# A change to a kernel

A Trainium2 kernel in Tile for eight cores. Each change is traced through the code before it is run; then its result is given, and at the end why.

## The inputs

From the reference program:

~~~python
kernel_name = 'mk_prb_d1_jaxref_r2_cb913a'
_drawn_inputs = setup_float32
def setup_float32(seed: int=0):
    np.random.seed(seed)
    _w = jnp.asarray
    def _L0_attn_setup():
        import jax, jax.numpy as jnp
        import numpy as np
        D_EMB = 512
        D_ATTN = 512
        NUM_HEADS = 16
        HEAD_DIM = D_ATTN // NUM_HEADS
        SEQ = 1024
        BS = 2
        key = jax.random.key(0)
        ks = jax.random.split(key, 6)
        s = 1.0 / np.sqrt(D_EMB)
        return {'x': jax.random.normal(ks[0], (BS, SEQ, D_EMB), dtype=jnp.float32), 'W_q': jax.random.uniform(ks[1], (D_ATTN, D_EMB), jnp.float32, -s, s), 'W_k': jax.random.uniform(ks[2], (D_ATTN, D_EMB), jnp.float32, -s, s), 'W_v': jax.random.uniform(ks[3], (D_ATTN, D_EMB), jnp.float32, -s, s), 'W_o': jax.random.uniform(ks[4], (D_ATTN, D_ATTN), jnp.float32, -s, s), 'b_o': jax.random.uniform(ks[5], (D_ATTN,), jnp.float32, -s, s)}
    _L0_attn_in = _L0_attn_setup()
    def _L0_ffn_setup():
        import jax, jax.numpy as jnp
        import numpy as np
        DIM = 512
        def _reference_tuple_inner(x, W_r, W_k, W_v, mu_r, mu_k):
            B, T, C = x.shape
            x_prev = jnp.concatenate([jnp.zeros((B, 1, C), x.dtype), x[:, :-1, :]], axis=1)
            xr = mu_r * x + (1.0 - mu_r) * x_prev
            xk = mu_k * x + (1.0 - mu_k) * x_prev
            r = jax.nn.sigmoid(jnp.einsum('btc,dc->btd', xr, W_r))
            k = jnp.einsum('btc,dc->btd', xk, W_k)
            k_act = jnp.square(jax.nn.relu(k))
            out = r * jnp.einsum('btc,dc->btd', k_act, W_v)
            new_state = x[:, -1, :]
            return (out, new_state)
        key = jax.random.key(0)
        ks = jax.random.split(key, 6)
        B, T, C = (8, 1024, DIM)
        x = jax.random.normal(ks[0], (B, T, C), dtype=jnp.float32)
        s = 1.0 / np.sqrt(C)
        W_r = jax.random.uniform(ks[1], (C, C), jnp.float32, -s, s)
        W_k = jax.random.uniform(ks[2], (C, C), jnp.float32, -s, s)
        W_v = jax.random.uniform(ks[3], (C, C), jnp.float32, -s, s)
        mu_r = jax.random.uniform(ks[4], (C,), jnp.float32)
        mu_k = jax.random.uniform(ks[5], (C,), jnp.float32)
        return {'x': x, 'W_r': W_r, 'W_k': W_k, 'W_v': W_v, 'mu_r': mu_r, 'mu_k': mu_k}
    _L0_ffn_in = _L0_ffn_setup()
    _d = {'L0_attn_x': _L0_attn_in['x'], 'L0_attn_W_q': _L0_attn_in['W_q'], 'L0_attn_W_k': _L0_attn_in['W_k'], 'L0_attn_W_v': _L0_attn_in['W_v'], 'L0_attn_W_o': _L0_attn_in['W_o'], 'L0_attn_b_o': _L0_attn_in['b_o'], 'L0_ffn_W_r': _L0_ffn_in['W_r'], 'L0_ffn_W_k': _L0_ffn_in['W_k'], 'L0_ffn_W_v': _L0_ffn_in['W_v'], 'L0_ffn_mu_r': _L0_ffn_in['mu_r'], 'L0_ffn_mu_k': _L0_ffn_in['mu_k']}
    _x0 = _d['L0_attn_x']
    _d['L0_attn_x'] = jax.random.normal(jax.random.fold_in(jax.random.key(0), 1), (4, 2048, 512), dtype=_x0.dtype)
    del _x0
    return _d
def setup_float32(seed=0):
    import zlib
    import numpy as np
    out = dict(_drawn_inputs(seed))
    spreads = {}
    factors = {'L0_attn_W_q': 6.755, 'L0_attn_W_k': 6.449, 'L0_ffn_W_r': 3.158, 'L0_ffn_mu_r': 6.455}
    for name, (base, spread) in spreads.items():
        noise = np.random.default_rng([zlib.crc32(name.encode()), seed]).standard_normal(out[name].shape)
        drawn = base * np.exp(spread * noise) if base else spread * noise
        out[name] = jnp.asarray(drawn.astype(out[name].dtype))
    for name, factor in factors.items():
        out[name] = (out[name] * factor).astype(out[name].dtype)
    return out
def setup_inputs():
    return {k: jnp.asarray(v).astype(jnp.bfloat16) for k, v in setup_float32(0).items()}
~~~

## The kernel

This version passes the check below. Parts that the changes do not touch are left out, as marked.

~~~python
import types
import numpy as np
import ml_dtypes
import concourse.bass as bass
from concourse import mybir
from concourse.libnrt import PhysicalAddress, get_dma_mask_from_physical, logical_to_physical_core_id
from concourse.kernels.custom_comms.operand import DstId, remote_transfer
BF = mybir.dt.bfloat16
F32 = mybir.dt.float32
I32 = mybir.dt.int32
OP = mybir.AluOpType
ACTF = mybir.ActivationFunctionType
SCALE = float(1.0 / np.sqrt(32.0))
SHIFT = 45.0
def input_shard_spec():
    return {}
def bits(mask):
    return [e for e in range(16) if mask >> e & 1]
def exact_path(tc, ins, outs, ident_d):
    nc = tc.nc
    xf = ins["L0_attn_x"][:, :, :].rearrange("b t c -> (b t) c")
    of = outs[0][:, :, :].rearrange("b t c -> (b t) c")
    names = {"Q": "L0_attn_W_q", "K": "L0_attn_W_k", "V": "L0_attn_W_v", "O": "L0_attn_W_o", "r": "L0_ffn_W_r", "k": "L0_ffn_W_k", "v": "L0_ffn_W_v"}
    with tc.sbuf_pool(name="fb", bufs=1) as fb, tc.sbuf_pool(name="fw", bufs=2) as fw, tc.psum_pool(name="fs", bufs=1) as fs, tc.psum_pool(name="fm", bufs=2) as fm, tc.psum_pool(name="fc", bufs=2) as fc:
        ident = fb.tile([128, 128], BF, name="f_id")
        nc.sync.dma_start(out=ident[:], in_=ident_d[:, :])
        WT = {}
        for n in names:
            w = fw.tile([128, 4, 512], BF, name="f_w", tag="f_w")
            nc.sync.dma_start(out=w[:], in_=ins[names[n]][:, :].rearrange("(n p) c -> p n c", p=128))
            WT[n] = fb.tile([128, 4, 512], BF, name="f_wt" + n)
            for k in range(4):
                m = fm.tile([128, 512], BF, name="f_m", tag="f_m")
# ... lines 34 to 36 left out
        mask = fb.tile([128, 4096], BF, name="f_mask")
        nc.gpsimd.memset(mask[:], 0.0)
        nc.gpsimd.affine_select(mask[:], mask[:], [[-1, 4096]], OP.is_ge, -1e9, base=2048, channel_multiplier=1)
        bo = fb.tile([128, 512], BF, name="f_bo")
        nc.sync.dma_start(out=bo[:], in_=ins["L0_attn_b_o"][:].unsqueeze(0).to_broadcast([128, 512]))
        mu = fb.tile([128, 2, 4], BF, name="f_mu")
        for i, n in enumerate(["L0_ffn_mu_r", "L0_ffn_mu_k"]):
            nc.sync.dma_start(out=mu[:, i, :], in_=ins[n][:].rearrange("(n p) -> p n", p=128))
        om = fb.tile([128, 2, 4], F32, name="f_om")
        nc.vector.tensor_scalar(om[:], mu[:], -1.0, 1.0, OP.mult, OP.add)
        xnT = fb.tile([128, 4, 2049], BF, name="f_xnT")
        nc.gpsimd.memset(xnT[:, :, 0:1], 0.0)
        QK = [fb.tile([128, 4, 2048], BF, name=f"f_qk{i}") for i in range(2)]
        V = fb.tile([128, 16, 512], BF, name="f_V")
        with tc.For_i(0, 4, 1) as b:
            for t in range(16):
                x = fw.tile([128, 512], BF, name="f_x", tag="f_x")
                nc.sync.dma_start(out=x[:], in_=xf[bass.ds(b * 2048 + t * 128, 128), :])
                s6 = fw.tile([128, 6], F32, name="f_s6", tag="f_s6")
                mv = fw.tile([128, 2], F32, name="f_mv", tag="f_mv")
                nc.vector.bn_stats(s6[:], x[:])
                nc.vector.bn_aggr(mv[:], s6[:])
                y = fw.tile([128, 1], F32, name="f_y", tag="f_y")
                a = fw.tile([128, 1], F32, name="f_a", tag="f_a")
                v = fw.tile([128, 1], F32, name="f_v", tag="f_v")
# ... lines 62 to 68 left out
                xn = fw.tile([128, 512], BF, name="f_xn", tag="f_xn")
                nc.vector.tensor_scalar(xn[:], x[:], mv[:, 0:1], y[:, 0:1], OP.subtract, OP.mult)
                m = fm.tile([128, 4, 128], BF, name="f_m", tag="f_m")
# ... lines 72 to 74 left out
            for i, n in enumerate("QK"):
                for g in range(4):
                    for c in range(4):
                        m = fm.tile([128, 512], F32, name="f_m", tag="f_m")
# ... lines 79 to 81 left out
            for t in range(16):
                m = fm.tile([128, 512], F32, name="f_m", tag="f_m")
                for k in range(4):
                    nc.tensor.matmul(m[:], lhsT=xnT[:, k, 1 + t * 128:129 + t * 128], rhs=WT["V"][:, k, :], start=k == 0, stop=k == 3)
                nc.vector.tensor_copy(V[:, t, :], m[:])
            with tc.For_i(0, 16, 1) as qt:
                x = fw.tile([128, 512], BF, name="f_x", tag="f_x")
                nc.sync.dma_start(out=x[:], in_=xf[bass.ds(b * 2048 + qt * 128, 128), :])
                qs = fb.tile([128, 4, 128], BF, name="f_qs")
                nc.vector.tensor_copy(qs[:], QK[0][:, :, bass.ds(qt * 128, 128)])
                xs = fb.tile([128, 4, 129], BF, name="f_xs")
                nc.vector.tensor_copy(xs[:], xnT[:, :, bass.ds(qt * 128, 129)])
                mk = fb.tile([128, 2048], BF, name="f_mk")
                nc.vector.tensor_copy(mk[:], mask[:, bass.ds(2048 - qt * 128, 2048)])
                ctx = fb.tile([128, 512], BF, name="f_ctx")
                for h in range(16):
                    g, off = h // 4, 32 * (h % 4)
                    s = fs.tile([128, 2048], F32, name="f_s")
                    for c in range(4):
                        nc.tensor.matmul(s[:, c * 512:(c + 1) * 512], lhsT=qs[off:off + 32, g, :], rhs=QK[1][off:off + 32, g, c * 512:(c + 1) * 512], start=True, stop=True, tile_position=(off, 0))
                    sm = fb.tile([128, 2048], F32, name="f_sm", tag="f_sm")
                    nc.vector.tensor_tensor(sm[:], s[:], mk[:], OP.add)
                    mx = fw.tile([128, 1], F32, name="f_mx", tag="f_mx")
                    nc.vector.tensor_reduce(mx[:], sm[:], mybir.AxisListType.X, OP.max)
                    nc.vector.tensor_scalar(mx[:], mx[:], -SCALE, None, OP.mult)
                    P = fb.tile([128, 2048], BF, name="f_P", tag="f_P")
                    l = fw.tile([128, 1], F32, name="f_l", tag="f_l")
                    nc.scalar.activation(P[:], sm[:], ACTF.Exp, bias=mx[:, 0:1], scale=SCALE, accum_out=l[:])
                    nc.vector.reciprocal(l[:], l[:])
                    PT = fb.tile([128, 16, 128], BF, name="f_PT", tag="f_PT")
                    for j in range(4):
                        m = fm.tile([128, 4, 128], BF, name="f_m", tag="f_m")
# ... lines 114 to 116 left out
                    cc = fc.tile([128, 32], F32, name="f_c", tag="f_c")
# ... lines 118 to 120 left out
                d = fb.tile([128, 4, 128], BF, name="f_d")
                nc.vector.tensor_tensor(d[:], xs[:, :, 0:128], xs[:, :, 1:129], OP.subtract)
                xx = [fb.tile([128, 4, 128], BF, name=f"f_xx{i}") for i in range(2)]
# ... lines 124 to 126 left out
                m = fm.tile([128, 512], F32, name="f_m", tag="f_m")
                for k in range(4):
                    nc.tensor.matmul(m[:], lhsT=xx[0][:, k, :], rhs=WT["r"][:, k, :], start=k == 0, stop=k == 3)
                th = fb.tile([128, 512], F32, name="f_th")
                nc.scalar.activation(th[:], m[:], ACTF.Tanh, scale=0.5)
                ka = fb.tile([128, 4, 128], BF, name="f_ka")
                kr = fb.tile([128, 128], BF, name="f_kr")
                for a in range(4):
                    m = fm.tile([128, 128], F32, name="f_m", tag="f_m")
# ... lines 136 to 139 left out
                m = fm.tile([128, 512], F32, name="f_m", tag="f_m")
# ... lines 141 to 145 left out
                m = fm.tile([128, 4, 128], BF, name="f_m", tag="f_m")
                for k in range(4):
                    nc.tensor.transpose(m[:, k, :], ctx[:, k * 128:(k + 1) * 128], ident[:])
                ct = fb.tile([128, 4, 128], BF, name="f_ct")
                nc.vector.tensor_copy(ct[:], m[:])
                m = fm.tile([128, 512], F32, name="f_m", tag="f_m")
                for k in range(4):
                    nc.tensor.matmul(m[:], lhsT=ct[:, k, :], rhs=WT["O"][:, k, :], start=k == 0, stop=k == 3)
                o = fw.tile([128, 512], BF, name="f_o", tag="f_o")
                nc.vector.tensor_tensor(o[:], th[:], m[:], OP.add)
                nc.sync.dma_start(out=of[bass.ds(b * 2048 + qt * 128, 128), :], in_=o[:])
def kernel(tc, ins, outs):
    nc = tc.nc
    x, out = ins["L0_attn_x"], outs[0]
    xf = x[:, :, :].rearrange("b t c -> (b t) c")
    of = out[:, :, :].rearrange("b t c -> (b t) c")
    pid = nc.sync.partition_id()
    b0 = (pid // 2) * 2048
    half = pid % 2
    ident_d = nc.inline_tensor(np.eye(128, dtype=ml_dtypes.bfloat16), name="ident_d")
    km = np.zeros((128, 2), np.float32)
    for p in range(128):
        km[p, (p // 32) % 2] = 1.0
    km_d = nc.inline_tensor(km, name="km_d")
    mm = np.zeros((128, 512), np.float32)
    for p in range(128):
        mm[p, 384 + p + 1:] = -1e9
    mm_d = nc.inline_tensor(mm, name="mm_d")
    tm = np.where(np.arange(128)[:, None] > np.arange(128)[None, :], -1e9, 0.0).astype(ml_dtypes.bfloat16)
    hm = np.zeros((128, 2, 2, 128), ml_dtypes.bfloat16)
    for r in range(128):
        for z in range(2):
            hm[r, 0, z, z * 64 + r % 64] = 1.0
            hm[r, 1, z, :] = tm[z * 64 + r % 64]
    hm_d = nc.inline_tensor(hm, name="hm_d")
    blocks = [(512, 512), (1024, 512), (0, 512), (1536, 256), (1792, 256)]
    import contextlib
    keep = contextlib.ExitStack()
    okp = keep.enter_context(tc.sbuf_pool(name="okp", bufs=1))
    ok = okp.tile([128, 1], I32, name="ok")
    with contextlib.ExitStack() as st:
        sb = st.enter_context(tc.sbuf_pool(name="sb", bufs=1))
        wk = st.enter_context(tc.sbuf_pool(name="wk", bufs=2))
        pp = st.enter_context(tc.sbuf_pool(name="pp", bufs=6))
        wn = st.enter_context(tc.sbuf_pool(name="wn", bufs=2))
        ps_s = st.enter_context(tc.psum_pool(name="ps_s", bufs=2))
        ps_a = st.enter_context(tc.psum_pool(name="ps_a", bufs=1))
        ps_m = st.enter_context(tc.psum_pool(name="ps_m", bufs=2))
        def T(shape, dt, name):
            return sb.tile(shape, dt, name=name)
        ET = mybir.EngineType
        ident = T([128, 128], BF, "ident")
        kmask = T([128, 2], F32, "kmask")
        hmask = T([128, 2, 2, 128], BF, "hmask")
        cmask = T([128, 512], F32, "cmask")
        xnT = T([128, 4, 2052], BF, "xnT")
        QT = T([128, 2, 2048], BF, "QT")
        KV2 = [T([128, 2, 2048], BF, "KA"), T([128, 2, 2048], BF, "KB")]
        V = T([128, 16, 8, 33], BF, "V")
        wcols = lambda n: 512 if n in "orkv" else 256
        WT = {n: T([128, 4, wcols(n)], BF, "wt" + n) for n in "QKV"}
        wmine = T([128, 4, 2, 128], BF, "wmine")
        wall = T([128, 8, 4, 2, 128], BF, "wall")
        SH = {"r": 0, "k": 1, "v": 2, "o": 3}
        def wrow(n, k):
            return wall[:, (k // 2)::2, SH[n], k % 2, :]
        mur = T([128, 2, 4], BF, "mu")
        omu = T([128, 2, 4], F32, "omu")
        bo = T([128, 512], BF, "bo")
        xb = T([128, 8, 512], BF, "xb")
        lall = T([128, 5, 4, 4, 2], F32, "lall")
        crow = T([128, 4, 512], BF, "crow")
        ones = T([128, 128], BF, "ones")
        zer = T([128, 512], BF, "zer")
        one = T([128, 1], BF, "one")
        fine = T([128, 5, 4, 4, 2], F32, "fine")
        okm = T([128, 1], BF, "okm")
        okn = T([128, 1], BF, "okn")
        LO, HI = slice(0, 64), slice(64, 128)
        ROW = [LO, HI]
        xin = {c: wk.tile([128, 4, 512], BF, name=f"xin{c}", tag="xin") for c in (1, 0, 2, 3)}
        wnat = {}
        def wload(n, name, eng, own=None):
            if own is not None:
                w = wn.tile([128, 2, 512], BF, name="wn" + n, tag="wn")
                src = ins[name][bass.ds(own * 256, 256), :]
            else:
                w = wn.tile([128, 4, 512], BF, name="wn" + n, tag="wn")
                src = ins[name][:, :]
            eng.dma_start(out=w[:], in_=src.rearrange("(n p) c -> p n c", p=128))
            wnat[n] = w
        apid = nc.scalar.partition_id()
        ahalf = apid % 2
        xr4 = lambda c: xf[bass.ds(b0 + c * 512, 512), :].rearrange("(n p) c -> p n c", p=128)
        xoff = [0, 2, 4, 6, 7]
        nc.vector.memset(zer[:], 0.0)
        for t in (0, 2):
            nc.sync.dma_start(out=xin[1][:, t:t + 2, :], in_=xr4(1)[:, t:t + 2, :])
        nc.scalar.dma_start(out=ident[:], in_=ident_d[:, :])
        wload("Q", "L0_attn_W_q", nc.scalar, ahalf)
        wload("K", "L0_attn_W_k", nc.scalar, ahalf)
        nc.sync.dma_start(out=xin[0][:], in_=xr4(0))
        wload("V", "L0_attn_W_v", nc.sync, half)
        nc.gpsimd.dma_start(out=kmask[:], in_=km_d[:, :])
        nc.gpsimd.memset(V[:, :, :, 32:33], 1.0)
        nc.gpsimd.memset(xnT[:, :, 0:2], 0.0)
        nc.gpsimd.memset(lall[:], 1.0)
        nc.gpsimd.memset(one[:], 1.0)
        nc.gpsimd.memset(ones[:], 1.0)
        nc.gpsimd.memset(crow[:], 0.0)
        nc.gpsimd.dma_start(out=hmask[:], in_=hm_d[:, :, :, :])
        nc.gpsimd.dma_start(out=cmask[:], in_=mm_d[:, :])
        def load_late():
            for c in (2, 3):
                nc.sync.dma_start(out=xin[c][:], in_=xr4(c))
            for i, name in enumerate(["L0_ffn_mu_r", "L0_ffn_mu_k"]):
                nc.sync.dma_start(out=mur[:, i, :], in_=ins[name][:].rearrange("(n p) -> p n", p=128))
            nc.sync.dma_start(out=bo[:], in_=ins["L0_attn_b_o"][:].unsqueeze(0).to_broadcast([128, 512]))
            for t, (q0, n) in zip(xoff, blocks):
                nc.sync.dma_start(out=xb[:, t:t + n // 256, :], in_=xf[bass.ds(b0 + half * (n // 2) + q0, n // 2), :].rearrange("(n p) c -> p n c", p=128))
        post = []
        def misc(shape, dt=F32):
            return ps_m.tile(shape, dt, name="misc", tag="misc")
        def evac(o, i, eng=None):
            if eng == "act":
                nc.scalar.copy(out=o, in_=i)
            elif eng == "post":
                post.append(lambda: nc.scalar.copy(out=o, in_=i))
            else:
                nc.vector.tensor_copy(o, i)
        def mm(z, o, lhsT, rhs, start, stop):
            nc.tensor.matmul(o, lhsT=lhsT, rhs=rhs, start=start, stop=stop, skip_group_check=True, tile_position=(64 * z, 0))
        def big(o, lhsT, rhs, start, stop):
            nc.tensor.matmul(o, lhsT=lhsT, rhs=rhs, start=start, stop=stop, skip_group_check=True)
        def wt_units(n, eng=None):
            cols = wcols(n)
            step = 1024 // cols
            def u(k0):
                m = misc([128, step, cols], BF)
                for kk in range(step):
                    for a in range(cols // 128):
                        nc.tensor.transpose(m[:, kk, a * 128:(a + 1) * 128], wnat[n][:, a, (k0 + kk) * 128:(k0 + kk + 1) * 128], ident[:])
                evac(WT[n][:, k0:k0 + step, :], m[:], eng)
            return [lambda k0=k0: u(k0) for k0 in range(0, 4, step)]
        def wload_shared():
            w = wn.tile([128, 4, 256], BF, name="wns", tag="wn")
            for i, name in enumerate(["L0_ffn_W_r", "L0_ffn_W_k", "L0_ffn_W_v", "L0_attn_W_o"]):
                nc.sync.dma_start(out=w[:, i, :], in_=ins[name][bass.ds((pid // 2) * 128, 128), bass.ds(half * 256, 256)])
            wnat["shared"] = w
        def wt_shared():
            m = misc([128, 4, 2, 128], BF)
            for i in range(4):
                for k in range(2):
                    nc.tensor.transpose(m[:, i, k, :], wnat["shared"][:, i, k * 128:(k + 1) * 128], ident[:])
            evac(wmine[:], m[:])
            f = lambda t, q: t[:].rearrange(q)
            cc.remote_dma_broadcast_einops(f(wall, "p r n k c -> p r (n k c)"), f(wmine, "p n k c -> p (n k c)"), remote_sem=sw, repeat="R p f -> S p R f")
            cc.wait_inc(sw, 16, acquire=[wall[:]], expected_ns=8000)
        def prep_units(c, eng=None):
            mv = wk.tile([128, 4, 2], F32, name="mv", tag="mv")
            rs = wk.tile([128, 4], F32, name="rs", tag="rs")
            xn = wk.tile([128, 4, 512], BF, name="xn", tag="xn")
            def stats(t):
                s6 = wk.tile([128, 6], F32, name="s6", tag="s6")
                nc.vector.bn_stats(s6[:], xin[c][:, t, :])
                nc.vector.bn_aggr(mv[:, t, :], s6[:])
            def rstd():
                v = wk.tile([128, 4], F32, name="v", tag="rv")
                y = wk.tile([128, 4], F32, name="y", tag="ry")
                a = wk.tile([128, 4], F32, name="a", tag="ra")
                nc.vector.tensor_scalar(v[:], mv[:, :, 1], 1e-5, None, OP.add)
                yi, vi = y[:].bitcast(I32), v[:].bitcast(I32)
                nc.vector.tensor_scalar(yi, vi, 1, None, OP.logical_shift_right)
                nc.vector.tensor_scalar(yi, yi, -1, 0x5F3759DF, OP.mult, OP.add)
                for it in range(2):
                    nc.vector.tensor_tensor(a[:], y[:], y[:], OP.mult)
                    nc.vector.scalar_tensor_tensor(a[:], a[:], -0.5, v[:], OP.mult, OP.mult)
                    o = rs if it == 1 else y
                    nc.vector.scalar_tensor_tensor(o[:], a[:], 1.5, y[:], OP.add, OP.mult)
            def norm(t):
                nc.vector.tensor_scalar(xn[:, t, :], xin[c][:, t, :], mv[:, t, 0:1], rs[:, t:t + 1], OP.subtract, OP.mult)
            def tr(t2):
                m = misc([128, 4, 256], BF)
                for k in range(4):
                    for tt in range(2):
                        nc.tensor.transpose(m[:, k, tt * 128:(tt + 1) * 128], xn[:, 2 * t2 + tt, k * 128:(k + 1) * 128], ident[:])
                p0 = 2 + c * 512 + t2 * 256
                evac(xnT[:, :, p0:p0 + 256], m[:])
            def proj(n, g, eng=eng):
                m = misc([128, 512])
                p0 = 2 + c * 512
                for k in range(4):
                    big(m[:], WT[n][:, k, g * 128:(g + 1) * 128], xnT[:, k, p0:p0 + 512], k == 0, k == 3)
                sl = slice(c * 512, c * 512 + 512)
                if n == "Q":
                    evac(QT[:, g, sl], m[:], eng)
                else:
                    if eng == "act":
                        for v in range(2):
                            nc.scalar.activation(KV2[v][:, g, sl], m[:], ACTF.Copy, scale=kmask[:, v:v + 1])
                        return
                    kt = wk.tile([128, 512], BF, name="kt", tag="kt")
                    evac(kt[:], m[:])
                    for v in range(2):
                        nc.vector.tensor_scalar(KV2[v][:, g, sl], kt[:], kmask[:, v:v + 1], None, OP.mult)
            def vproj(t2, eng=eng):
                m = misc([128, 2, 8, 32])
                for tt in range(2):
                    p0 = 2 + c * 512 + (2 * t2 + tt) * 128
                    for k in range(4):
                        big(m[:, tt].rearrange("p h d -> p (h d)"), xnT[:, k, p0:p0 + 128], WT["V"][:, k, :], tt == 0 and k == 0, k == 3)
                evac(V[:, 4 * c + 2 * t2:4 * c + 2 * t2 + 2, :, 0:32], m[:], eng)
            return types.SimpleNamespace(stats=stats, rstd=rstd, norm=norm, tr=tr, proj=proj, v=vproj)
        def max_units():
            us = []
            cn = wn.tile([128, 4, 4, 128], BF, name="cn", tag="wn")
            cm = wk.tile([128, 4, 4, 2], F32, name="cm", tag="cm", bufs=1)
            us.append(lambda: nc.gpsimd.memset(cn[:], 0.0))
            for p in range(4):
                g, v = p // 2, p % 2
                for qts in ((0, 2), (1,), (3,)):
                    def u(p=p, g=g, v=v, qts=qts):
                        b = [misc([128, 512]) for _ in range(2)]
                        o = 0
                        for qt in qts:
                            nk = (qt + 1) * 128
                            for z in range(2):
                                mm(z, b[z][:, o:o + nk], QT[ROW[z], g, qt * 128:qt * 128 + 128], KV2[v][ROW[z], g, 0:nk], o == 0, True)
                            o += nk
                        for z in range(2):
                            o = 0
                            for qt in qts:
                                nk = (qt + 1) * 128
                                j = wk.tile([128, 512], BF, name="j", tag="junk", bufs=1)
                                nc.vector.tensor_tensor_reduce(j[:, 0:nk], b[z][:, o:o + nk], cmask[:, 512 - nk:512], 1.0, -3e38, OP.add, OP.max, accum_out=cm[:, p, qt, z:z + 1])
                                o += nk
                    us.append(u)
            def u2(p0):
                for p in (p0, p0 + 1):
                    nc.vector.tensor_scalar(cn[:, p, :, 0:65:64], cm[:, p, :, :], -1.0, None, OP.mult)
                m = misc([128, 2, 4, 128], BF)
                for p in range(2):
                    for qt in range(4):
                        nc.tensor.transpose(m[:, p, qt, :], cn[:, p0 + p, qt, :], ident[:])
                evac(crow[:, p0:p0 + 2, :], m[:].rearrange("q p t r -> q p (t r)"))
            us.append(lambda: u2(0))
            us.append(lambda: u2(2))
            return us
        F_t = {}
        def ffn_units(bi):
# ... lines 396 to 398 left out
            xo = wk.tile([128, 4, 260], BF, name="xo", tag="xo")
            d = wk.tile([128, 4, 256], BF, name="d", tag="d", bufs=1)
            xx = [wk.tile([128, 4, 256], BF, name=f"xx{i}", tag=f"xx{i}") for i in range(2)]
            ka = wk.tile([128, 4, 256], BF, name="ka", tag="ka")
            th = wk.tile([128, 2, 512], F32, name="th", tag="th", bufs=1)
            Ft = wk.tile([128, 2, 512], BF, name="Ft", tag="Ft", bufs=4)
            F_t[bi] = Ft
            def load():
                nc.sync.dma_start(out=xo[:, :, 0:no + 1], in_=xnT[:, :, bass.ds(half * no + (q0 + 1), no + 1)])
            def diff(k):
                nc.gpsimd.tensor_tensor(d[:, k, 0:no], xo[:, k, 0:no], xo[:, k, 1:no + 1], OP.subtract)
            def mix(i, k):
                nc.vector.tensor_scalar(xx[i][:, k, 0:no], d[:, k, 0:no], omu[:, i, k:k + 1], None, OP.mult)
                nc.gpsimd.tensor_tensor(xx[i][:, k, 0:no], xx[i][:, k, 0:no], xo[:, k, 1:no + 1], OP.add)
            def bias(t, h):
                sl = slice(256 * h, 256 * h + 256)
                nc.gpsimd.tensor_tensor(xb[:, xoff[bi] + t, sl], xb[:, xoff[bi] + t, sl], bo[:, sl], OP.add)
            def rproj(t):
                m = misc([128, 512])
                for k in range(4):
                    big(m[:].rearrange("p (a c) -> p a c", a=4), xx[0][:, k, t * 128:(t + 1) * 128], wrow("r", k), k == 0, k == 3)
                post.append(lambda: nc.scalar.activation(th[:, t, :], m[:], ACTF.Tanh, scale=0.5))
            def kproj(h):
                na = 512 // no
                m = misc([128, na, no])
                for aa in range(na):
                    a = na * h + aa
                    for k in range(4):
                        big(m[:, aa, :], wall[:, 2 * a + k // 2, SH["k"], k % 2, :], xx[1][:, k, 0:no], aa == 0 and k == 0, k == 3)
                kr = wk.tile([128, 4, 256], BF, name="kr", tag="kr")
                nc.vector.tensor_scalar(kr[:, 0:na, 0:no], m[:], float(np.sqrt(0.5)), 0.0, OP.mult, OP.max)
                nc.vector.tensor_tensor(ka[:, na * h:na * h + na, 0:no], kr[:, 0:na, 0:no], kr[:, 0:na, 0:no], OP.mult)
            def vproj(t):
                m = misc([128, 512])
                for k in range(4):
                    big(m[:].rearrange("p (a c) -> p a c", a=4), ka[:, k, t * 128:(t + 1) * 128], wrow("v", k), k == 0, k == 3)
                nc.vector.scalar_tensor_tensor(th[:, t, :], th[:, t, :], 1.0, m[:], OP.add, OP.mult)
                for h in range(2):
                    nc.gpsimd.tensor_tensor(Ft[:, t, 256 * h:256 * h + 256], th[:, t, 256 * h:256 * h + 256], xb[:, xoff[bi] + t, 256 * h:256 * h + 256], OP.add)
            return types.SimpleNamespace(load=load, diff=diff, mix=mix, bias=bias, r=rproj, k=kproj, v=vproj, nt=nt, nk=4 * no // 512)
        def consts():
            nc.vector.tensor_scalar(omu[:], mur[:], -1.0, 1.0, OP.mult, OP.add)
        CT = [wk.tile([128, 2, 2, n // 2], BF, name=f"ct{i}", tag="ct") for i, (q0, n) in enumerate(blocks)]
        CX = [T([128, 2, 2, n // 2], BF, f"cx{i}") for i, (q0, n) in enumerate(blocks)]
        wide = lambda i: 514 if i == 4 else 512
        OO = [wk.tile([128, n // 256, wide(i)], BF, name=f"oo{i}", tag="oo") for i, (q0, n) in enumerate(blocks)]
        OG = [nc.dram_tensor(f"og{i}", [128, 8, n // 256, 512], BF) if i < 3 else T([128, 8, n // 256, wide(i)], BF, f"og{i}") for i, (q0, n) in enumerate(blocks)]
        nc.gpsimd.memset(OG[4][:, :, :, 512:514], 1.0)
        with tc.collective(replica_groups=[list(range(8))], shared_outs=[wall[:]] + [t[:] for t in CX] + [t[:, :, :, :] for t in OG], sems=11) as cc:
            sx, sg, sw = cc.sems[:5], cc.sems[5:10], cc.sems[10]
            def exch(bi):
                for arm in tc.SwitchCoreId([mybir.EngineType.Pool], n=512):
                    ps = arm.pa.phys
                    me = arm.logical % 8
                    ts = []
                    for h in range(2):
                        pd = (ps & ~1) | h
                        sel = bits(get_dma_mask_from_physical(ps, pd))
                        sel = sel[:8] if h == 0 else sel[-8:]
                        ts.append(remote_transfer(dst_ids=[DstId(rid=arm.pa.rid, pnc=PhysicalAddress.from_phys(pd).pnc)], dma_engine_mask=sum(1 << e for e in sel), remote_sem=sx[bi].sem, src=CT[bi][:, h], dst=CX[bi][:, me % 2]))
                    cc.remote_dma_fused(ts)
                cc.wait_inc(sx[bi], 16, acquire=[CX[bi][:]], expected_ns=1500)
            def gather(bi):
                q0, n = blocks[bi]
                for arm in tc.SwitchCoreId([mybir.EngineType.Pool, mybir.EngineType.SP], n=512):
# ... lines 464 to 468 left out
                    if me == 0:
                        cc.wait_inc(sg[bi], 64, acquire=[OG[bi][:, :, :, :]])
                        ov = of.rearrange("(b r) c -> b r c", b=4)[:, q0:q0 + n, :].rearrange("b (h t p) c -> p b h t c", h=2, p=128)
                        if n == 256:
                            ov = of.rearrange("(b r) c -> b r c", b=4)[:, q0:q0 + n, :].rearrange("b (h p) c -> p b h c", p=128)
                            for h in range(2):
                                nc.sync.dma_start(out=ov[:, :, h, :], in_=OG[bi][:, h::2, 0, 0:512])
                        else:
                            for b in range(4):
                                nc.sync.dma_start(out=ov[:, b], in_=OG[bi][:, 2 * b:2 * b + 2, :, :])
            ctxs = {}
            def ctr(bi):
                q0, n = blocks[bi]
                nq, no = n // 128, n // 2
                ctx = ctxs[bi]
                m = misc([128, 2, 2, no], BF)
                for e in range(nq):
                    for g in range(2):
                        hf, off = divmod(e * 128, no)
                        nc.tensor.transpose(m[:, hf, g, off:off + 128], ctx[:, e, g * 128:(g + 1) * 128], ident[:])
                evac(CT[bi][:], m[:])
                exch(bi)
            def oproj(bi, t):
                m = misc([128, 512])
                for k in range(4):
                    big(m[:].rearrange("p (a c) -> p a c", a=4), CX[bi][:, k // 2, k % 2, t * 128:(t + 1) * 128], wrow("o", k), k == 0, k == 3)
                nc.vector.tensor_tensor(OO[bi][:, t, 0:512], m[:], F_t[bi][:, t, :], OP.add)
            ck = dict(pe=0.0, act=0.0, dve=0.0, pool=0.0)
            banks = [0.0, 0.0]
            end = {}
            units = []
            LAT = 130.0
            def add(name, fn, deps=(), pe=1052.0, mode=128, chain=(), nb=1, pre=0.0):
                units.append(types.SimpleNamespace(name=name, fn=fn, deps=list(deps), pe=pe, mode=mode, chain=list(chain), nb=nb, pre=pre))
            def ready(u):
                return max([0.0] + [end[d] + l for d, l in u.deps]) if all(d in end for d, l in u.deps) else 1e18
            def issue(u):
# ... lines 506 to 517 left out
                free = None
                for e, d in u.chain:
                    t = ck[e] = max(ck[e], t + LAT) + d
                    free = free or t + LAT
# ... lines 522 to 525 left out
            def pick(only=None):
                for u in [u for u in units if not u.pe]:
                    e = u.chain[0][0] if u.chain else None
                    if only is not None and u.name not in only:
                        continue
# ... lines 531 to 554 left out
            def flush():
                while post:
                    post.pop(0)()
            def make_steps(bi):
                q0, n = blocks[bi]
                nkt = (q0 + n) // 128
                order = list(range(q0 // 128, nkt)) + list(range(q0 // 128))
                w = 512 // n
                order = [tuple(order[a:a + w]) for a in range(0, len(order), w)]
                return [(bi, p, i, i == order[0], i == order[-1]) for p in range(4) for i in order]
            S, acc, Pt, tS, tP = {}, {}, {}, {}, {}
            sfree, accf = [0.0, 0.0], [0.0]
            def geo(st):
                q0, n = blocks[st[0]]
                tiles = []
                for j, kt in enumerate(st[2]):
                    lo = max(0, kt * 128 - q0)
                    tiles.append((kt, lo, j * n - (lo if j else 0), kt * 128 >= q0))
                return q0, n, tiles, tiles[0][1], tiles[-1][2] + n
            def cost(cols):
                return max(25.0, cols / 1.95)
            def sstep(st):
# ... lines 577 to 580 left out
                m = ps_s.tile([128, 2, 512], F32, name="S", tag="S")
# ... lines 582 to 589 left out
                            for k in range(2):
                                w = 64 + 64 * k
                                for z in range(2):
                                    mm(z, m[:, z, lo:lo + w], hmask[ROW[z], 0, k, :], hmask[ROW[z], 1, k, 0:w], False, False)
                                t += cost(w)
                        for z in range(2):
                            mm(z, m[:, z, lo:n], ones[ROW[z], :], crow[ROW[z], p, q0 + lo:q0 + n], False, True)
                        t += cost(n - lo)
                ck["pe"] = t
                tS[st] = t + LAT
            def expstep(st):
                bi, p, ks, first, last = st
                q0, n, tiles, lo0, hi0 = geo(st)
                exact = q0 == 0
                P = pp.tile([128, 2, 512], BF, name="P", tag="P")
                Pt[st] = P
                nc.scalar.activation(P[:, :, lo0:hi0], S.pop(st)[:, :, lo0:hi0], ACTF.Exp, bias=(0.0 if exact else -SHIFT), scale=SCALE)
                if not exact:
                    for i, lo, cb, dia in tiles:
                        if dia:
                            d = P[:, :, cb + lo:cb + lo + 128]
                            nc.gpsimd.affine_select(d, d, [[0, 2], [1, 128]], OP.is_ge, 0.0, base=0, channel_multiplier=-1)
                ex = 2 * (hi0 - lo0) / 1.2 + 51.0
                ck["act"] = max(ck["act"], tS.pop(st)) + ex
                sfree.append(ck["act"] + LAT)
                tP[st] = ck["act"] + LAT
                if not exact:
                    for _ in [d for d in tiles if d[3]]:
                        ck["pool"] = max(ck["pool"], tP[st]) + 350.0
                        tP[st] = ck["pool"] + LAT
                return ex
            def pvstep(st):
                bi, p, ks, first, last = st
                q0, n, tiles, lo0, hi0 = geo(st)
                nq = n // 128
                g, v = p // 2, p % 2
                P = Pt.pop(st)
                if bi not in ctxs:
                    ctxs[bi] = wk.tile([128, 4, 256], BF, name="ctx", tag="ctx")
                ctx = ctxs[bi]
                if first:
                    acc[p] = [ps_a.tile([128, 4, 2, 33], F32, name=f"acc{z}", tag=f"acc{z}") for z in range(2)]
                t = max(ck["pe"], tP.pop(st), accf[0] if first else 0.0)
                for a, (i, lo, cb, dia) in enumerate(tiles):
                    for e in range(lo // 128, nq):
                        t += 50.0
                        for hh in range(2):
                            for z in range(2):
                                mm(z, acc[p][z][:, e, hh, :], P[ROW[z], hh, cb + e * 128:cb + (e + 1) * 128], V[ROW[z], i, 4 * g + v + 2 * hh, :], first and a == 0 and e == lo // 128 and hh == 0, last)
                if last:
                    t1 = wk.tile([128, 4, 2, 33], F32, name="t1", tag="t1")
                    t2 = wk.tile([128, 4, 2, 33], F32, name="t2", tag="t2")
                    rl = wk.tile([128, 4, 2], F32, name="rl", tag="rl")
                    nc.vector.tensor_copy(t1[:, 0:nq], acc[p][1][:, 0:nq])
                    nc.vector.tensor_tensor(t2[:, 0:nq], acc[p][0][:, 0:nq], t1[:, 0:nq], OP.add)
                    nc.vector.tensor_scalar(lall[:, bi, p, 0:nq, :], t2[:, 0:nq, :, 32], 1e-37, None, OP.max)
                    nc.vector.reciprocal(rl[:, 0:nq], lall[:, bi, p, 0:nq, :])
                    for hh in range(2):
                        h = 4 * g + v + 2 * hh
                        nc.vector.tensor_tensor(ctx[:, 0:nq, h * 32:h * 32 + 32], t2[:, 0:nq, hh, 0:32], rl[:, 0:nq, hh:hh + 1].to_broadcast([128, nq, 32]), OP.mult)
                    d = max(ck["dve"], t + LAT)
                    accf[0] = d + 250.0 * nq / 2 + LAT * 2
                    ck["dve"] = d + 700.0 + 190.0 * nq
                    if p == 3:
                        end[f"ctx{bi}"] = ck["dve"] + LAT
                ck["pe"] = t
            def spin(n):
                b = misc([128, 512])
                for _ in range(n):
                    big(b[:, 0:256], zer[:, 0:128], zer[:, 0:256], True, True)
            with tc.manual_schedule(engines={ET.PE, ET.Activation, ET.DVE}):
                spin(18)
                p1 = prep_units(1, "act")
                p0 = prep_units(0, 'post')
                for t in range(4):
                    p1.stats(t)
                for n in "QK":
                    for u in wt_units(n, "act"):
                        u()
                p1.rstd()
                spin(5)
                for t in range(4):
                    p1.norm(t)
                for t2 in range(2):
                    p1.tr(t2)
                for t in range(4):
                    p0.stats(t)
                p1.proj("Q", 0)
                p0.rstd()
                p1.proj("K", 0)
                for t in range(4):
                    p0.norm(t)
                for u in wt_units("V", "act"):
                    u()
            with tc.manual_schedule(engines={ET.PE, ET.Activation, ET.DVE, ET.Pool}):
                load_late()
                wload_shared()
                end["Ls"] = 0.0
                end.update({"n00": 0.0, "n02": 0.0, "n01": 0.0, "tr10": 0.0})
                end["n03"] = 500.0
                end["tr11"] = 0.0
                def add_ln(c, pu, dep=()):
                    for t in range(4):
                        add(f"s{c}{t}", lambda t=t: pu.stats(t), dep, pe=0.0, chain=[("dve", 750.0)])
                    add(f"rs{c}", pu.rstd, [(f"s{c}{t}", 0) for t in range(4)], pe=0.0, chain=[("dve", 1700.0)])
                    for t in range(4):
                        add(f"n{c}{t}", lambda t=t: pu.norm(t), [(f"rs{c}", 0)], pe=0.0, chain=[("dve", 323.0)])
                def add_tr(c, pu):
                    for t2 in range(2):
                        add(f"tr{c}{t2}", lambda t2=t2: pu.tr(t2), [(f"n{c}{2 * t2}", 0), (f"n{c}{2 * t2 + 1}", 0)], pe=856.0, chain=[("dve", 670.0)])
                def add_p(c, pu, what):
                    for w in what.split():
                        fn = (lambda w=w: pu.v(int(w[1]))) if w[0] == "V" else (lambda w=w: pu.proj(w[0], int(w[1])))
                        add(f"{w}{c}", fn, [(f"tr{c}0", 0), (f"tr{c}1", 0)], chain=[("dve", 598.0), ("dve", 526.0)] if w[0] == "K" else [("act", 478.0)])
                prevf = [None]
                def add_fl(bi, dep=[]):
                    f = ffn_units(bi)
                    q0 = blocks[bi][0]
                    c = q0 // 512
                    old = [(f"fr{prevf[0]}0", 0), (f"fk{prevf[0]}0", 0)] if prevf[0] is not None else []
                    prevf[0] = bi
                    add(f"fl{bi}", f.load, [(f"tr{c}1", 2000)] + ([(f"tr{c - 1}1", 2000)] if c and q0 % 512 == 0 else []) + old + dep, pe=0.0)
                    for k in range(4):
                        add(f"fd{bi}{k}", lambda k=k: f.diff(k), [(f"fl{bi}", 3000)], pe=0.0, chain=[("pool", 623.0)])
                    for i in range(2):
                        for k in range(4):
                            add(f"f{'mn'[i]}{bi}{k}", lambda i=i, k=k: f.mix(i, k), [(f"fd{bi}{k}", 0), ("consts", 0)], pe=0.0, chain=[("dve", 196.0), ("pool", 623.0)])
                    for t in range(f.nt):
                        for h in range(2):
                            add(f"fb{bi}{t}{h}", lambda t=t, h=h: f.bias(t, h), [(f"fn{bi}{k}", 0) for k in range(4)], pe=0.0, chain=[("pool", 623.0)])
                    return f
                def add_f(bi, f):
                    for t in range(f.nt):
                        add(f"fr{bi}{t}", lambda t=t: f.r(t), [(f"fm{bi}{k}", 0) for k in range(4)] + [("ws", 10000)], chain=[("act", 478.0)])
                    for h in range(f.nk):
                        add(f"fk{bi}{h}", lambda h=h: f.k(h), [(f"fn{bi}{k}", 0) for k in range(4)] + [("ws", 10000)], chain=[("dve", 602.0), ("dve", 335.0)])
                    for t in range(f.nt):
                        add(f"fv{bi}{t}", lambda t=t: f.v(t), [(f"fk{bi}{h}", 0) for h in range(f.nk)] + [(f"fr{bi}{t}", 0), (f"fb{bi}{t}0", 0), (f"fb{bi}{t}1", 0), ("ws", 10000)], chain=[("dve", 602.0), ("pool", 1246.0)])
                def add_ctr(bi):
                    add(f"ctr{bi}", lambda: ctr(bi), [(f"ctx{bi}", 0)], pe=856.0 * blocks[bi][1] / 512, chain=[("dve", 598.0)])
                def add_o(bi):
                    nt = blocks[bi][1] // 256
                    for t in range(nt):
                        add(f"o{bi}{t}", lambda t=t: oproj(bi, t), [(f"ctr{bi}", 5500), (f"fv{bi}{t}", 0), ("ws", 10000)], chain=[("dve", 602.0)])
                    add(f"g{bi}", lambda: gather(bi), [(f"o{bi}{t}", 0) for t in range(nt)], pe=0.0)
                mx = max_units()
                def add_mx(k, dep):
                    add(f"mx{k}", mx[k], [(d, 0) for d in dep], pe=[263.0, 131.0, 263.0][(k - 1) % 3], mode=64, chain=[("dve", [1340.0, 670.0, 1204.0][(k - 1) % 3])], nb=2)
                add("ws", wt_shared, [("Ls", 3500)], pe=856.0, chain=[("dve", 598.0)])
                add_tr(0, p0)
                add_p(0, p0, "K0 V0 V1")
                p2 = prep_units(2, "post")
                add_ln(2, p2)
                add("mx0", mx[0], pe=0.0, chain=[("pool", 1000.0)])
                add("Q1b", lambda: p1.proj("Q", 1, "post"), chain=[("act", 478.0)])
                add("K1b", lambda: p1.proj("K", 1, "post"), chain=[("dve", 598.0), ("dve", 526.0)])
                add_p(0, p0, "K1")
                add_tr(2, p2)
                add_p(2, p2, "K0 Q0 V0 V1 K1 Q1")
                add("consts", consts, [("V12", 0)], pe=0.0, chain=[("dve", 80.0)])
                f0 = add_fl(0, [("V12", 0)])
                add_ctr(0)
                add_p(0, p0, "Q0")
                for k in range(1, 7):
                    add_mx(k, ("Q00", "K00"))
                    if k == 2:
                        add_p(0, p0, "Q1")
                p3 = prep_units(3)
                add_ln(3, p3, [("Q10", 0)])
                add("mx13", mx[13], [(f"mx{k}", 0) for k in range(7)], pe=856.0, chain=[("dve", 598.0)], pre=250.0)
                add_f(0, f0)
                for k in range(7, 13):
                    add_mx(k, ("Q10", "K10"))
                add_o(0)
                add("mx14", mx[14], [(f"mx{k}", 0) for k in range(7, 13)], pe=856.0, chain=[("dve", 598.0)], pre=250.0)
                add_tr(3, p3)
                f1 = add_fl(1)
                add_ctr(1)
                add_p(3, p3, "K0 Q0 V0 V1")
                add_f(1, f1)
                add_o(1)
                add_p(3, p3, "K1 Q1")
                f2 = add_fl(2)
                add_ctr(2)
                add_f(2, f2)
                add_o(2)
                f3 = add_fl(3)
                add_ctr(3)
                add_f(3, f3)
                add_o(3)
                f4 = add_fl(4)
                add_f(4, f4)
                need = {1: ["Q02", "K02", "V02", "V12"], 2: ["mx13", "ctr0"], 3: ["K03", "Q03", "V03", "V13", "ctr1"], 4: ["ctr2"]}
                allst = [s for b in range(5) for s in make_steps(b)]
                def before(st):
                    bi, p, i, first, last = st
                    if bi == 0 and i[0] < 4:
                        force(["K00"])
                    elif p == 2 and first:
                        force({0: ["Q1b", "K1b", "K10"], 1: ["K12", "Q12"], 2: ["mx14"], 3: ["K13", "Q13"], 4: []}[bi])
                    elif p == 0 and first and bi:
                        force(need[bi])
                pend = []
                hold = [0]
                def pv_one():
                    st = pend.pop(0)
                    if st[0] == 0 and st[2][0] < 4:
                        force(["V00", "V10"])
                    pvstep(st)
                sstep(allst[0])
                p1.v(0, "post")
                p1.v(1, "post")
                since = 0.0
                left = sum(2 * (geo(st)[4] - geo(st)[3]) / 1.2 + 51.0 for st in allst)
                for k, st in enumerate(allst):
                    if k + 1 < len(allst):
                        before(allst[k + 1])
                    ex = expstep(st)
                    if st[3]: print('DBG', st, {k:round(v/1000,1) for k,v in ck.items()}, [u.name for u in units][:8])
                    since += ex
                    left -= ex
                    every = max(0.0, left - 16000.0) / max(1.0, sum(u.pe for u in units) / 1052.0)
                    if st[0] == 0:
                        every = min(every, 1000.0)
                    flush()
                    pend.append(st)
                    nxt = allst[k + 1] if k + 1 < len(allst) else None
                    if nxt and sfree[0] <= ck["pe"] + 50.0:
                        sstep(nxt)
                        nxt = None
                    for _ in range(2):
                        if pend and (len(pend) >= 5 or max(tP[pend[0]], accf[0] if pend[0][3] else 0.0) <= ck["pe"] + 50.0):
                            pv_one()
                    if nxt:
                        sstep(nxt)
                    if len(pend) >= 3 and max(tP[pend[0]], accf[0] if pend[0][3] else 0.0) <= ck["pe"] + 50.0:
                        pv_one()
                    while True:
                        u = pick()
                        if not u or (since < every and ck["act"] - ck["pe"] < 0.6 * u.pe):
                            break
                        if since >= every:
# ... lines 832 to 854 left out
~~~

## The check

Each version is built for the chip and then run in the instruction-level simulator with its race detector on. The run must end, and the outputs must be finite and agree with the reference within bounds. A version can fail by a data race, a semaphore race, a deadlock, NaN or inf, wrong values, a read of memory that it has not written, or a refusal by the build. The simulator fills memory that was never written with NaN and refuses most reads of bytes that still belong to an earlier tile. Tile gives a tile its slot at its first write; tiles of one tag take their slots in the order in which the code first writes them, while other ready work may be reordered; a deadlock over slots is found when the kernel is built.

## Change 1, to the kernel above

~~~diff
--- before.py
+++ after.py
@@ -244,7 +244,7 @@
         nc.scalar.dma_start(out=ident[:], in_=ident_d[:, :])
         wload("Q", "L0_attn_W_q", nc.scalar, ahalf)
         wload("K", "L0_attn_W_k", nc.scalar, ahalf)
-        nc.sync.dma_start(out=xin[0][:], in_=xr4(0))
+        nc.scalar.dma_start(out=xin[0][:], in_=xr4(0))
         wload("V", "L0_attn_W_v", nc.sync, half)
         nc.gpsimd.dma_start(out=kmask[:], in_=km_d[:, :])
         nc.gpsimd.memset(V[:, :, :, 32:33], 1.0)
@@ -672,6 +672,8 @@
                     p1.norm(t)
                 for t2 in range(2):
                     p1.tr(t2)
+                for u in wt_units("V", "act"):
+                    u()
                 for t in range(4):
                     p0.stats(t)
                 p1.proj("Q", 0)
@@ -679,8 +681,6 @@
                 p1.proj("K", 0)
                 for t in range(4):
                     p0.norm(t)
-                for u in wt_units("V", "act"):
-                    u()
             with tc.manual_schedule(engines={ET.PE, ET.Activation, ET.DVE, ET.Pool}):
                 load_late()
                 wload_shared()
@@ -737,7 +737,8 @@
                     add(f"mx{k}", mx[k], [(d, 0) for d in dep], pe=[263.0, 131.0, 263.0][(k - 1) % 3], mode=64, chain=[("dve", [1340.0, 670.0, 1204.0][(k - 1) % 3])], nb=2)
                 add("ws", wt_shared, [("Ls", 3500)], pe=856.0, chain=[("dve", 598.0)])
                 add_tr(0, p0)
-                add_p(0, p0, "K0 V0 V1")
+                add("K00", lambda: p0.proj("K", 0, "act"), [("tr00", 0), ("tr01", 0)], chain=[("act", 960.0)])
+                add_p(0, p0, "V0 V1")
                 p2 = prep_units(2, "post")
                 add_ln(2, p2)
                 add("mx0", mx[0], pe=0.0, chain=[("pool", 1000.0)])
~~~

### Trace

1. The hunks in order.
   - Hunk 1: the load of `xin[0]` moves from `nc.sync` to `nc.scalar`, with the source still `xr4(0)`.
   - Hunks 2 and 3: the two `wt_units("V", "act")` units move from the end of the first manual block to just after `p1.tr`. They touch tag `misc` (ps_m, 2 slots), `WT["V"]` and `wnat["V"]`.
   - Hunk 4: unit `K00` is now added by hand with `p0.proj("K", 0, "act")`, dependencies `tr00` and `tr01`, and chain act 960. `V0 V1` stay in `add_p`.

2. Hunk 1, the address. `xr4 = lambda c: xf[bass.ds(b0 + c * 512, 512), :]` uses `b0 = (pid // 2) * 2048`, and `pid = nc.sync.partition_id()`. The file makes a second id for the scalar queue: `apid = nc.scalar.partition_id()`, `ahalf = apid % 2`, and every scalar load with a runtime offset uses `ahalf` (`wload("Q", ..., nc.scalar, ahalf)`). Sync loads use `half` or `b0`.

3. Question: can a DMA issued by the scalar engine use an offset built from a sync register? The engines have separate instruction streams, and values are per engine: a register becomes a value by `nc.<engine>.snap(reg)`, and the values are cached per engine. The Trainium skill's architecture page says that each engine has its own sequencer and program counter. The scalar sequencer would need to evaluate `(pid // 2) * 2048` from a register that belongs to SP.

4. Test against other uses. `wload_shared` uses `pid` and `half` on `nc.sync` only. `load_late` uses `b0` and `half` on `nc.sync`. `load` in `ffn_units` uses `half` on `nc.sync`. The scalar DMAs are `ident_d` (static), Q and K (`ahalf`). The printed code therefore has no cross-engine use of `pid`; the separate `apid` has no other purpose than to give the scalar queue its own value. `xr4(0)` is evaluated with offset `b0 + 0`, which still holds `pid`, so the constant chunk index does not remove it. This new operand is not a register value of the issuing engine, and an instruction lowered with it names a register its engine does not own; the builder is the place where that shows.

5. Hunk 1, the data otherwise. `xin` has tag `xin` with bufs 2, first writes in order 1, 0, 2, 3. `xin[1]` is written first by sync, then `xin[0]` by scalar, with `load_late` later. The slot order is kept in code order. The shape [128, 4, 512] BF is unchanged and the semaphores are Tile's, so this part closes.

6. Hunk 2, `wnat["V"]`. Its tile has tag `wn` with bufs=2 and is the third after Q and K. Its DMA is written early in code and waits for release of Q's slot, after Q's `wt_units`. V's transposes now come after `p1.tr(1)`, which follows both Q and K `wt_units`; the release is already ahead on PE, so no cycle forms. In code order the DMA on sync is behind `xin[1]` only. `wns` (fourth use) reuses K's slot, and `cn` (the fifth) needs V's slot, freed by these transposes: earlier now.

7. PSUM `misc` in the first block. For V, `cols` = 256, `step` = 4, so one unit: `range(0, 4, 4)`, tile [128, 4, 256] BF = 2048 bytes, one bank. This corrects the two units of step 1 to one. Order: tr(0), tr(1), V unit, Q proj, K proj. Each is evacuated at once: `tr` by vector, V by scalar copy, Q by scalar, K by two scalar activations. Two slots rotate and every release is earlier in program order. On ACT the V copy precedes the Q copy, as on PE. On DVE the `p0.stats` follow the `tr` evacuations. No cycle arises.

8. The `xin[0]` arrival. `p0.stats` reads `xin[0]` on DVE and waits for the DMA. The scalar queue issues it behind the K load, ahead of any ACT work that needs slots; `wload("Q")` and `wload("K")` take fresh slots. Nothing in it blocks.

9. Hunk 4. `p0 = prep_units(0, 'post')`, and `proj(self, n, g, eng=eng)` accepts "act" third. It issues `nc.scalar.activation(KV2[v][:, g, sl], m[:], ACTF.Copy, scale=kmask[:, v:v + 1])` for v = 0, 1: PSUM read fp32, SBUF write bf16, scale [128, 1] fp32; `p1.proj("K", 0)` runs the same form with eng "act". Readers of `KV2` at columns 0:512 come through `force(["K00"])`. The name `K00` is kept, with the same dependencies as `add_p`. The `chain` has one act entry, as the Q units have. Bodies of `issue`, `pick` and `force` are partly left out; the chain's shape is already used.

10. Question: does an immediate copy on ACT within a unit clash with exp order? It queues behind earlier exps; those need S tiles from PE already issued. `kt` loses one rotation, harmless. This closes.

11. Weighing. Hunks 2 to 4 hold. The address in hunk 1 is a sync-engine value on a scalar-queue DMA, and the fault would be met first, at build, on every schedule. The remaining doubt is whether the builder rewrites the value for the other engine; the Trainium skill does not say. The forecast is a refusal by the build.

Verdict before the run: the build refuses it (chance of passing: 15 in 100).

### Result

The version was refused by the build.

~~~text
AssertionError: Invalid engine Activation for AP AP(tensor=DRamTensorHandle(name='L0_attn_x', shape=VecI64([4, 2048, 512]), dtype=dt.bfloat16, base_partition=0, manual_sbuf_range=None, manual_base_name=None, donated_from=None), offset=RuntimeValue(val=BinaryOp(left=RuntimeValue(val=BinaryOp(left=RuntimeValue(val=BinaryOp(left=RuntimeValue(val=RegisterHandle(name="SP_tmp_partition_id_94", engine=SP), min_val=0, max_val=7, guaranteed_mod_val=0, out_of_modulus=1), right=RuntimeValue(val=2, min_val=2, max_val=2, guaranteed_mod_val=0, out_of_modulus=2), op=python_divide), min_val=0, max_val=3, guaranteed_mod_val=0, out_of_modulus=1), right=RuntimeValue(val=2048, min_val=2048, max_val=2048, guaranteed_mod_val=0, out_of_modulus=2048), op=mult), min_val=0, max_val=6144, guaranteed_mod_val=0, out_of_modulus=2048), right=RuntimeValue(val=512, min_val=512, max_val=512, guaranteed_mod_val=0, out_of_
~~~

## Trying a fix

Steps 3 and 4 of the trace found this fault. The message, cut at its end, rejects engine Activation for an AP of L0_attn_x whose offset divides SP_tmp_partition_id_94 (engine=SP) by 2 and multiplies it by 2048: that is b0, reached through xr4(0) on nc.scalar. The scalar load needs the same row offset built from apid.

~~~diff
--- before.py
+++ after.py
@@ -245,5 +245,5 @@
         wload("Q", "L0_attn_W_q", nc.scalar, ahalf)
         wload("K", "L0_attn_W_k", nc.scalar, ahalf)
-        nc.scalar.dma_start(out=xin[0][:], in_=xr4(0))
+        nc.scalar.dma_start(out=xin[0][:], in_=xf[bass.ds((apid // 2) * 2048, 512), :].rearrange("(n p) c -> p n c", p=128))
         wload("V", "L0_attn_W_v", nc.sync, half)
         nc.gpsimd.dma_start(out=kmask[:], in_=km_d[:, :])
~~~

The offset (apid // 2) * 2048 spans 0 to 6144, with 512 rows inside each batch, exactly what xr4(0) named, and apid belongs to the issuing engine as ahalf does for Q and K. The load stays on the scalar queue. Tiles and space totals do not change. The remaining risk is a second fault hidden by the build refusal, in the moved V unit or in K00 with its copies on ACT; steps 6 to 10 found none. Chance of passing: 87 in 100.

The patched version passed the check.

The run confirms that an offset built from `apid` is accepted on the scalar queue, and that the version then passes; it was not run on a chip. The patch cures the fault, adds no order, and keeps the load on `nc.scalar` with every other hunk. Its cost is a second copy of the row formula; giving `xr4` a base argument would avoid that. No run tested the moved V unit or the new `K00` alone.

## Why change 1 failed

The rule comes from the message: the access pattern of a DMA may hold runtime values only of the engine that issues it. The Trainium skill's architecture page gives the ground, since each engine has its own instruction stream and sequencer. Before the change, this load and every other printed user of `b0` or `half` stood on `nc.sync`, where `pid` was made, and the scalar loads of Q and K used `ahalf`.

On a chip. The build refuses this version, so no program exists and nothing reaches a chip.

The trace in hindsight. Steps 2 to 4 decided it: they followed `xr4` to `b0` and `pid`, and saw that `apid` exists for the scalar queue.

Step 1 is false in "the two `wt_units("V", "act")` units". `wcols("V")` is 256, so `step` is 4 and there is one unit; step 7 put this right. Step 9 misquotes the signature: the code has `def proj(n, g, eng=eng)`, without `self`, so "act" is still the third argument. Step 9 is also too narrow in saying that the readers of `KV2` come through `force(["K00"])`: the `mx` units read the same columns, and the first six that do so wait for `K00` through their dependencies.

The builder's behaviour that step 11 left as a doubt is settled by the message: it does not rewrite an SP value for the Activation engine. Step 9 named the left-out bodies of `issue`, `pick` and `force` and leaned on the chain's shape being in use. The patched version keeps that edit, and the early V transposes of steps 6 and 7, and passes the check.

To carry over. When a DMA with a runtime offset moves to another engine's queue, trace the offset through every helper to the `partition_id()` call or other register value behind it, and check that the engine that now issues the DMA holds that value.
